# A change to a kernel

A Trainium2 kernel in raw Bass. Each change is traced through the code before it is run; then its result is given, and at the end why.

## The inputs

From the reference program:

~~~python
kernel_name = 'mk_flamingo_gated_d1_seqx_r2_0bf9e9'
~~~

The reference program's inputs, by name, type and shape:

~~~text
x: float32 [16, 256, 1024]
ctx_512: float32 [16, 256, 256]
g_xattn: float32 [1]
g_ffn: float32 [1]
L0_ffn_w_cls: float32 [64, 1024]
L0_ffn_bias: float32 [64]
L0_ffn_w_gate_up: float32 [32, 1024, 1024]
L0_ffn_w_down: float32 [32, 512, 1024]
~~~

## The kernel

This version passes the check below. Parts that the changes do not touch are left out, as marked.

~~~python
from contextlib import ExitStack
import concourse.bass as bass
from concourse import mybir
F32 = mybir.dt.float32
F16 = mybir.dt.float16
I32 = mybir.dt.int32
U32 = mybir.dt.uint32
ALU = mybir.AluOpType
ACT = mybir.ActivationFunctionType
AXX = mybir.AxisListType.X
P = 128
D = 32
G = 4
KV = 8
NH = G * KV
S = 256
T2 = S // P
H = NH * D
KB = H // P
NROUTED = 32
NALL = 64
TOPK = 8
# ... lines 23 to 29 left out
XS_SCALE = 64.0
C_SCALE = 16.0
W_SCALE = 256.0
A_SCALE = 32.0
# ... lines 34 to 44 stand in the diff
    def __init__(self, engine, sem, base=0):
        self.engine, self.sem, self.base, self.n = engine, sem, base, 0
# ... lines 47 to 50 left out
    def wait(self, value=None):
        self.engine.wait_ge(self.sem, self.base + self.n if value is None else value)
    def close(self, steps):
        assert self.n == steps, (self.n, steps)
def gated_block_kernel(nc, x, ctx_512, g_xattn, g_ffn, w_cls, bias, w_gate_up, w_down, out, nb=16, ne=NROUTED):
    ntok = nb * S
    x_v = x.rearrange("b (t p) h -> b p t h", p=P)
    c_v = ctx_512.rearrange("b (t p) h -> b p t h", p=P)
# ... lines 59 to 67 left out
    with ExitStack() as whole:
# ... lines 69 to 73 left out
        psum = whole.enter_context(nc.psum_tensor("psum", [P, 8, 512], F32))
        ident = sb("ident", [P, P], F16)
        spare = sb("spare", [P, 4])
        filled = sb("filled", [1, NROUTED], I32)
        first = ExitStack()
        stack.append(first)
        qd = sb("qd", [P, 2, T2, NH, 3, D], F16)
        qs = sb("qs", [98, 2, NH, S], F16)
        x1 = sb("x1", [P, T2, H])
        xr = sb("xr", [P, T2, H])
        xn = sb("xn", [P, T2, H])
        cx = sb("cx", [P, T2, KV, D])
        kd = sb("kd", [P, T2, KV, 98], F16)
        vd = sb("vd", [P, 2, T2, KV, 98], F16)
        ks = sb("ks", [98, 2, KV, S], F16)
        mx = sb("mx", [P, T2, NH])
# ... lines 90 to 96 left out
        xs = sb("xs", [P, T2, 2, H], F16)
        xt = sb("xt", [P, 2, T2, KB, P], F16)
# ... lines 99 to 102 left out
        rstd = sb("rstd", [P, 2, T2])
        nmr = sb("nmr", [P, 2, T2])
        half = sb("half", [P, T2])
        pbias = sb("pbias", [P, 1])
        recip = sb("recip", [P, T2, G])
        gates = sb("gates", [P, 2])
        tgate = sb("tgate", [P, 2])
# ... lines 110 to 138 left out
        carry = sb("carry", [P, NROUTED])
# ... lines 140 to 158 left out
        ps_s = psum[:, 0:2, :]
# ... lines 160 to 162 left out
        ps_x16 = psum[:, 7, :].bitcast(F16)
# ... lines 164 to 167 left out
        x1_in, cx_in, xr_in = sem("x1_in"), sem("cx_in"), sem("xr_in")
        mrow_in = [sem("mrow_in0"), sem("mrow_in1")]
        x2_out, pairs_out = sem("x2_out"), sem("pairs_out")
        lists_set, lists_out = sem("lists_set"), sem("lists_out")
# ... lines 172 to 176 left out
        dve_order = sem("dve_order")
# ... lines 178 to 183 left out
        nmr_ready = sem("nmr_ready")
        qhi_ready = sem("qhi_ready")
        xn_ready = sem("xn_ready")
        qlo_ready = sem("qlo_ready")
# ... lines 188 to 190 left out
        x_full, x_free = sem("x_full"), sem("x_free")
        s_full, s_free = sem("s_full"), sem("s_free")
        stack_ready = sem("stack_ready")
        mpair_ready = sem("mpair_ready")
# ... lines 195 to 200 left out
        xs_ready = sem("xs_ready")
        lneg_ready, lexp_ready = sem("lneg_ready"), sem("lexp_ready")
        mask_ready = sem("mask_ready")
        entry_ready = sem("entry_ready")
        stage1 = sem("stage1")
        wpair_hi, wpair_lo = sem("wpair_hi"), sem("wpair_lo")
        gt_full, gt_free = sem("gt_full"), sem("gt_free")
        gu_full = sem("gu_full")
# ... lines 209 to 259 stand in the diff
            sp.dma_start(gates[:, 0:1], g_xattn.rearrange("(a b) -> a b", a=1).to_broadcast([P, 1])).then_inc(small_in, 16)
# ... lines 261 to 268 stand in the diff
                if not is_first(b):
                    sp.wait_ge(qlo_ready, 2 * b)
                    sp.wait_ge(kd_ready, b)
                sp.dma_start(x1[:], x_v[b]).then_inc(x1_in, 16)
                sp.dma_start(cx[:], c_v[b].rearrange("p t (k d) -> p t k d", d=D)).then_inc(cx_in, 16)
            def maxima_rows(b, par, hf):
                sp.wait_ge(x_free, fill_m(b, hf))
                hs = hf * NH // 2
                for part in range(2):
                    sp.dma_start(qs[96 + part:97 + part, par, hs:hs + NH // 2, :],
                                 mrow[16 * part:16 * part + 16, hf, :]).then_inc(mrow_in[hf], 16)
            def load_r(b):
# ... lines 281 to 303 stand in the diff
                if not (isinstance(n, int) and n < WRING):
                    sp.wait_ge(wpair_lo, n - WRING + 1)
                if i < FB:
                    for h in range(2):
                        sp.dma_start(wraw[:, r, :].rearrange("p (k h f) -> p k h f", k=KB, h=2)[:, :, h, :],
                                     gu_v[e][:, :, h, i * P:(i + 1) * P]).then_inc(w_in[r], 16)
                else:
                    for h in range(2):
                        sp.dma_start(wraw[:, r, h * 1024:(h + 1) * 1024].rearrange("p (k f) -> p k f", k=FB // 2),
                                     dn_v[e][:, 2 * h:2 * h + 2, (i - FB) * 512:(i - FB + 1) * 512]).then_inc(w_in[r], 16)
            def get_slots(e, par):
# ... lines 315 to 324 stand in the diff
            sp.wait_ge(pairs_out, 16 * nb)
# ... lines 326 to 337 left out
        def _(pool):
# ... lines 339 to 365 left out
            n0 = pool_n[0]
# ... lines 367 to 369 left out
            def power(which, n):
                pool.wait_ge(var_ready, n)
                pool.tensor_tensor(rstd[:, which], veps[:, which], half[:], ALU.pow).then_inc(rstd_ready, 1)
            def norm1(b):
# ... lines 374 to 387 stand in the diff
                        continue
                    u = 2 * kv + tt
                    pool.wait_ge(phi_dve if tt == 0 else phi_act, 8 * b + kv + 1)
                    if not (is_first(b) and kv < 4):
                        pool.wait_ge(v_full, 8 * b + kv - 3)
# ... lines 393 to 425 stand in the diff
            pool.wait_ge(pairs_out, 16 * nb)
            pool.wait_ge(x2_out, 16 * nb)
            pool.memset(xg[:], 0.0).then_inc(pool_order, 1)
            n0 += nb + 1
            pool.wait_ge(pool_order, n0)
# ... lines 431 to 458 left out
        def _(act):
            act.wait_ge(small_in, 64)
# ... lines 461 to 474 stand in the diff
                    act.wait_ge(x_full, of_p(b - 1, "K1"))
                    act.wait_ge(vd_ready, b)
                for c in (0, 2):
                    act.activation(kd[:, :, :, c * D:(c + 1) * D], cx[:], ACT.Copy, scale=C_SCALE).then_inc(khi_ready, 1)
            def hi_x(b):
                act.wait_ge(nmr_ready, nth_norm2(b))
                if not is_first(b):
                    act.wait_ge(x_full, of_r(b - 1, "X3"))
                    act.wait_ge(pairs_out, 16 * b)
# ... lines 484 to 494 stand in the diff
                               ACT.Copy).then_inc(x_free, 1)
            def m_rows(b, hf):
                act.wait_ge(x_full, fill_m(b, hf))
# ... lines 498 to 509 stand in the diff
                    act.activation(lexp[:, t], lg[:, t], ACT.Exp, bias=lneg[:, t:t + 1],
                                   scale=1.0 / (XS_SCALE * W_SCALE)).then_inc(lexp_ready, 1)
# ... lines 512 to 515 left out
            def exps(b, kv):
                for tt in range(2):
                    u = 2 * kv + tt
                    act.wait_ge(t_full, 16 * b + u + 1)
                    if not (is_first(b) and kv < 2):
                        act.wait_ge(*(low_done(b, kv - 2, tt) if kv >= 2 else low_done(b - 1, kv + KV - 2, tt)))
                    act.activation(prob[:, u % 4], ps_t[:, tt], ACT.Exp, bias=pbias[:],
                                   scale=1.0 / (XS_SCALE * C_SCALE * float(D) ** 0.5)).then_inc(t_free, 1)
            def high_probs(b, kv):
                u = 2 * kv + 1
                act.wait_ge(t_free, 16 * b + u + 1)
# ... lines 527 to 569 stand in the diff
                act.wait_ge(w_in[r], 32 * (2 * e + i // WRING + 1))
                if i >= WRING:
                    act.wait_ge(gu_full, 2 * (FB * e + i - WRING + 1))
                elif not is_first(e):
                    if i == 0:
                        act.wait_ge(gu_full, 2 * FB * e)
# ... lines 576 to 581 stand in the diff
                if not (isinstance(n, int) and n < 2):
                    act.wait_ge(a32_ready, n - 1)
                act.activation(sg[:, j % 2], ps_gu[:, j % 2, 0], ACT.Silu, scale=1.0 / (XS_SCALE * W_SCALE)).then_inc(sg_ready, 1)
# ... lines 585 to 590 left out
            def y_out(e, par, m):
# ... lines 592 to 595 left out
                act.activation(ys[:, c, n * 512:(n + 1) * 512], ps_y[:, m % 2], ACT.Copy,
                               scale=slots[:, par, c, 1:2].bitcast(F32)).then_inc(y_free, 1)
            def step2(e, par, last):
# ... lines 599 to 604 left out
                for m in range(8):
                    if m == 0 and not last:
                        split_hi(e + 1, 0)
# ... lines 608 to 615 stand in the diff
            setup = Tally(dve, dve_order)
# ... lines 617 to 631 left out
            def norm_stats(src, which, tally):
                for t in range(T2):
                    for c in range(2):
                        tally.add(dve.bn_stats(stats[:, which, t, c], src[:, t, 512 * c:512 * c + 512]))
                tally.wait()
                carry_wait(tally)
                for t in range(T2):
                    tally.add(dve.bn_aggr(mv[:, which, t], stats[:, which, t]))
# ... lines 640 to 649 stand in the diff
                                            ALU.mult, ALU.add)
                    if t == 0:
                        tally.add(ins)
                ins.then_inc(xn_ready, 1)
            def stats_q(b, tally):
                dve.wait_ge(x1_in, 16 * (b + 1))
                norm_stats(x1, 0, tally)
# ... lines 657 to 662 stand in the diff
                dve.scalar_tensor_tensor(out=kd[:, :, :, D:2 * D].rearrange("p t k d -> p (t k) d"),
                                         in0=cx[:].rearrange("p t k d -> p (t k) d"), scalar=C_SCALE,
                                         in1=kd[:, :, :, 0:D].rearrange("p t k d -> p (t k) d"),
                                         op0=ALU.mult, op1=ALU.subtract).then_inc(kd_ready, 1)
            def keep_k(b, par):
                dve.wait_ge(kd_ready, b + 1)
# ... lines 669 to 684 stand in the diff
                    dve.wait_ge(x_full, fill_m(b - 1, hf))
                src = mx[:, :, hf * 16:hf * 16 + 16]
                link(dve.tensor_scalar(mpair[:, hf, :, 0, :], src, -1.0 / M_SCALE, None, ALU.mult), tally)
                dve.scalar_tensor_tensor(out=mpair[:, hf, :, 1, :], in0=src, scalar=-1.0 / M_SCALE,
                                         in1=mpair[:, hf, :, 0, :], op0=ALU.mult, op1=ALU.subtract).then_inc(mpair_ready, 1)
            def high_probs(b, kv):
                u = 2 * kv
                dve.wait_ge(t_free, 16 * b + u + 1)
                if not (is_first(b) and kv < 4):
                    dve.wait_ge(v_full, 8 * b + kv - 3)
                dve.tensor_copy(phi[:, u % 8], prob[:, u % 4]).then_inc(phi_dve, 1)
            def low_probs(b, kv):
                u = 2 * kv
                dve.wait_ge(phi_dve, 8 * b + kv + 1)
                dve.tensor_tensor(plo[:, u % 8], prob[:, u % 4], phi[:, u % 8], ALU.subtract).then_inc(plo_dve, 1)
            def heads_out(b, kv, tally):
                dve.wait_ge(v_full, 8 * b + kv + 1)
                link(dve.reciprocal(recip[:], ps_v[:, :, :, D]), tally)
                dve.tensor_tensor(at[:, :, G * kv:G * kv + G, :], ps_v[:, :, :, 0:D],
                                  recip[:].unsqueeze(3).to_broadcast([P, T2, G, D]), ALU.mult).then_inc(v_free, 1)
            def residual(b, tally):
                dve.wait_ge(xr_in, 16 * (b + 1))
                dve.wait_ge(v_free, 8 * (b + 1))
                if not is_first(b):
                    dve.wait_ge(x2_out, 16 * b)
                    dve.wait_ge(xs_ready, b)
                dve.scalar_tensor_tensor(out=x2[:].rearrange("p t h -> p (t h)"), in0=at[:].rearrange("p t h d -> p (t h d)"),
                                         scalar=tg_at[:], in1=xr[:].rearrange("p t h -> p (t h)"),
                                         op0=ALU.mult, op1=ALU.add).then_inc(x2_ready, 1)
# ... lines 714 to 720 stand in the diff
                    dve.wait_ge(xhi_ready, 2 * b + t + 1)
                    ins = dve.tensor_tensor(xs[:, t, 1], xn[:, t], xs[:, t, 0], ALU.subtract)
# ... lines 723 to 727 left out
            def router_a(b, tally):
                dve.wait_ge(x_full, of_r(b, "L"))
                dve.tensor_reduce(lg[:], ps_x[:, 0:2 * T2 * NALL].rearrange("p (t a e) -> p t e a", t=T2, a=2),
                                  AXX, ALU.add).then_inc(x_free, 1)
                dve.wait_ge(x_free, of_r(b, "L"))
                link(dve.tensor_reduce(lmax[:], lg[:], AXX, ALU.max), tally)
                dve.tensor_scalar(lneg[:], lmax[:], -1.0 / (XS_SCALE * W_SCALE), None, ALU.mult).then_inc(lneg_ready, 1)
# ... lines 735 to 767 left out
            def router_c(b, tally):
# ... lines 769 to 780 left out
                if not is_first(b):
                    dve.wait_ge(lists_out, 16 * T2 * TOPK * b)
                tally.add(dve.tensor_scalar(dest[:], picked[:, 0], NO_SLOT, None, ALU.add))
                tally.add(dve.tensor_copy(entry[:, :, 1].bitcast(F32), picked[:, 1]))
# ... lines 785 to 868 stand in the diff
                dve.tensor_copy(xgt[:, par, part, :, c * P:(c + 1) * P],
                                ps_g16[u % 2].rearrange("p (k t) -> p k t", k=KB)).then_inc(gt_free, 1)
# ... lines 871 to 883 left out
            def step2(e, par, last):
# ... lines 885 to 889 left out
                if not last:
                    for u in range(8):
                        take_t(e + 1, 1 - par, u)
                    split_lo(e + 1, 0)
# ... lines 894 to 901 stand in the diff
            pe.wait_ge(consts, 2)
            pe.wait_ge(setup_act, 2)
            pe.wait_ge(setup_dve, 3)
            for u in range(2):
                if u:
                    pe.wait_ge(setup_dve, 4)
                for k in range(KB):
                    mm = pe.transpose(ps_x16[:, k * NALL:(k + 1) * NALL], wcpair[:, u, k * P:(k + 1) * P], ident[0:NALL, 0:NALL])
                mm.then_inc(wc_t, 1)
            pe.wait_ge(setup_dve, 5)
# ... lines 912 to 925 stand in the diff
                take_bank(of_p(b, f"Q{kv}"))
                for g in range(G):
                    for t in range(T2):
                        mm = pe.transpose(ps_x16[0:96, g * S + t * P:g * S + (t + 1) * P],
                                          qd[:, par, t, G * kv + g].rearrange("p c d -> p (c d)"), ident[:])
                mm.then_inc(x_full, 1)
            def m_transpose(b, hf):
                pe.wait_ge(mpair_ready, 2 * b + hf + 1)
                take_bank(fill_m(b, hf))
# ... lines 935 to 952 stand in the diff
                for tt in range(2):
                    n = 16 * b + 2 * kv + tt
                    if not (isinstance(n, int) and n < 2):
                        pe.wait_ge(t_free, n - 1)
                    for pr in range(2):
                        h = G * kv + 2 * pr
                        mm = pe.matmul(ps_t[:, tt, 512 * pr:512 * pr + 512], ks[0:98, par, kv, tt * P:(tt + 1) * P],
                                       qs[0:98, par, h:h + 2, :], start=True, stop=True)
                    mm.then_inc(t_full, 1)
            def values(b, par, kv):
# ... lines 963 to 970 left out
                for t in range(T2):
                    for g in range(G):
                        c0 = g * S + t * P
                        for tt in range(2):
# ... lines 975 to 977 left out
                            pe.matmul(ps_v[:, t, g, 0:D], phi[:, r, c0:c0 + P], vd[:, par, tt, kv, D:2 * D],
                                      start=False, stop=False)
# ... lines 980 to 994 stand in the diff
                for t in range(T2):
                    for part in range(2):
                        for k in range(KB):
                            mm = pe.matmul(ps_x[:, t * 2 * NALL:(t + 1) * 2 * NALL], xt[:, part, t, k, :],
# ... lines 999 to 1001 left out
            def counts(b):
# ... lines 1003 to 1008 left out
                pe.matmul(ps_x[:, n:2 * n], tri[:], m1, start=False, stop=True)
# ... lines 1010 to 1048 stand in the diff
            def t_rows(e, us):
                for u in us:
                    c, part = u // 2, u % 2
# ... lines 1052 to 1056 left out
                    for k in range(KB):
                        mm = pe.transpose(ps_g16[u % 2][:, k * P:(k + 1) * P], xg[:, c, part, k * P:(k + 1) * P], ident[:])
# ... lines 1059 to 1134 left out
~~~

## The check

Each version is built for the chip and then run in the instruction-level simulator with its race detector on. The run must end, and the outputs must be finite and agree with the reference within bounds. A version can fail by a data race, a semaphore race, a deadlock, NaN or inf, wrong values, a read of memory that it has not written, or a refusal by the build. The simulator fills memory that was never written with NaN and refuses most reads of bytes that still belong to an earlier tile.

## Change 1, to the kernel above

~~~diff
--- before.py
+++ after.py
@@ -34,11 +34,7 @@
 M_SCALE = 32768.0
 P_LOG = 12
 NO_SLOT = float(1 << 20)
-FILLS_AHEAD = ["K0", "K1", "Q0", "Q1", "Q2", "Q3", "M0", "Q4", "Q5", "Q6", "Q7"]
-FILLS = ["K0", "K1", "Q0", "M1", "Q1", "Q2", "X0", "X1", "X2", "X3", "Q3", "M0", "Q4", "L", "Q5", "Q6", "C", "Q7"]
-FILLS_FIRST = [f for f in FILLS if f[0] not in "XLC"]
-FILLS_LAST = [f for f in FILLS if f[0] in "XLC" or f == "M1"]
-FILLS_BEHIND = [f for f in FILLS if f[0] in "XLC"]
+FILLS = ["K0", "Q0", "X1", "Q1", "M1", "X2", "Q2", "X3", "K1", "Q3", "L", "Q4", "Q5", "M0", "Q6", "Q7", "X0", "C"]
 CHUNKS = FB + 2
 WRING = 3
 class Tally:
@@ -209,51 +205,43 @@
         sg_ready, a32_ready = sem("sg_ready"), sem("a32_ready")
         ahi_ready, alo_ready = sem("ahi_ready"), sem("alo_ready")
         y_full, y_free = sem("y_full"), sem("y_free")
+        def on(b, lag):
+            return not isinstance(b, int) or 0 <= b + lag < nb
+        def at_step(b, n):
+            return isinstance(b, int) and b == n
+        def fills_of(step):
+            lag = {"K": 1, "Q": 1, "M": 1, "X": -2, "L": -2, "C": -2}
+            return [f for f in FILLS if on(step, {"M1": 0, "X0": -1}.get(f, lag[f[0]]))]
         def nth_fill(step, name):
-            if not isinstance(step, int):
-                return len(FILLS_AHEAD) + len(FILLS_FIRST) + len(FILLS) * (step - 1) + FILLS.index(name) + 1
-            if step == -1:
-                return FILLS_AHEAD.index(name) + 1
-            if step == 0:
-                return len(FILLS_AHEAD) + FILLS_FIRST.index(name) + 1
-            base = len(FILLS_AHEAD) + len(FILLS_FIRST) + len(FILLS) * (step - 1)
-            if step < nb - 1:
-                return base + FILLS.index(name) + 1
-            if step == nb - 1:
-                return base + FILLS_LAST.index(name) + 1
-            return base - len(FILLS) + len(FILLS_LAST) + FILLS_BEHIND.index(name) + 1
+            if isinstance(step, int):
+                return sum(len(fills_of(i)) for i in range(-2, step)) + fills_of(step).index(name) + 1
+            return nth_fill(2, name) + len(FILLS) * (step - 2)
         def of_p(b, name):
             return nth_fill(b - 1, name)
         def of_r(b, name):
-            return nth_fill(b + 1, name)
+            return nth_fill(b + 1 if name == "X0" else b + 2, name)
         def fill_m(b, hf):
             return nth_fill(b, "M1") if hf else of_p(b, "M0")
         def nth_norm1(b):
-            return b + 1 if isinstance(b, int) and b < 2 else 2 * b - 1
+            return 2 * b - 2 + (max(0, 3 - b) if isinstance(b, int) else 0)
         def nth_norm2(b):
-            return 2 * b + 4 - (max(0, b - (nb - 3)) if isinstance(b, int) else 0)
+            return 2 * b + 5 - (max(0, b + 4 - nb) if isinstance(b, int) else 0)
         def loops(eng, step):
-            step(0, 0)
-            step(1, 1)
-            with eng.Fori(0, (nb - 4) // 2) as i:
-                step(2 * i + 2, 0)
+            for b in range(-2, 3):
+                step(b, b % 2)
+            with eng.Fori(0, (nb - 6) // 2) as i:
                 step(2 * i + 3, 1)
-            step(nb - 2, 0)
-            step(nb - 1, 1)
-        def has_r(b):
-            return not is_first(b)
-        def has_p(b):
-            return not (isinstance(b, int) and b == nb - 1)
-        def has_a(b):
-            return not (isinstance(b, int) and b >= nb - 2)
+                step(2 * i + 4, 0)
+            for b in range(nb - 3, nb + 3):
+                step(b, b % 2)
+        def is_first(b):
+            return isinstance(b, int) and b == 0
         def loops2(eng, step):
             step(0, 0, False)
             with eng.Fori(0, (ne - 2) // 2) as i:
                 step(2 * i + 1, 1, False)
                 step(2 * i + 2, 0, False)
             step(ne - 1, 1, True)
-        def is_first(b):
-            return isinstance(b, int) and b == 0
         block = whole.enter_context(nc.Block())
         @block.sync
         def _(sp):
@@ -261,8 +249,6 @@
             sp.dma_start(gates[:, 1:2], g_ffn.rearrange("(a b) -> a b", a=1).to_broadcast([P, 1])).then_inc(small_in, 16)
             sp.dma_start(bias_b[:], bias.rearrange("(a b) -> a b", a=1).to_broadcast([P, NALL])).then_inc(small_in, 16)
             sp.dma_start(wcraw, w_cls).then_inc(small_in, 16)
-            sp.dma_start(x1[:], x_v[0]).then_inc(x1_in, 16)
-            sp.dma_start(cx[:], c_v[0].rearrange("p t (k d) -> p t k d", d=D)).then_inc(cx_in, 16)
             sp.wait_ge(consts, 1)
             sp.dma_start(lists_all, empty[:].rearrange("p a w -> p (a w)")).then_inc(lists_set, 16)
             def load_a(b):
@@ -281,23 +267,29 @@
                 if not is_first(b):
                     sp.wait_ge(x2_ready, b)
                 sp.dma_start(xr[:], x_v[b]).then_inc(xr_in, 16)
-            def store(b):
+            def store_x2(b):
                 sp.wait_ge(x2_ready, b + 1)
                 sp.dma_start(o_v[b], x2[:]).then_inc(x2_out, 16)
+            def store_pairs(b):
                 sp.wait_ge(xs_ready, b + 1)
                 sp.dma_start(pairs_v[b], xs[:].rearrange("p t a h -> p t (a h)")).then_inc(pairs_out, 16)
             def step(b, par):
-                if has_a(b):
+                if on(b, 2):
                     load_a(b + 2)
-                maxima_rows(b, par, 1)
-                if has_r(b):
-                    store(b - 1)
-                load_r(b)
-                if has_p(b):
+                if on(b, 0):
+                    maxima_rows(b, par, 1)
+                if on(b, -1):
+                    store_x2(b - 1)
+                if on(b, 0):
+                    load_r(b)
+                if on(b, 1):
                     maxima_rows(b + 1, 1 - par, 0)
-            load_a(1)
-            maxima_rows(0, 0, 0)
-            loops(sp, step)
+                if on(b, -1):
+                    store_pairs(b - 1)
+                if at_step(b, nb - 1):
+                    sp.wait_ge(x_full, of_p(nb - 1, "Q7"))
+                    for i in range(WRING):
+                        weights(0, i)
             def weights(e, i):
                 r = i % WRING
                 n = CHUNKS * e + i
@@ -315,10 +307,7 @@
                 if not (isinstance(e, int) and e < 2):
                     sp.wait_ge(added, 16 * CT * (e - 1))
                 sp.dma_start(slots[:, par], lists_v[e]).then_inc(slots_in[par], 16)
-            sp.wait_ge(x_full, of_p(nb - 1, "Q7"))
-            for i in range(WRING):
-                weights(0, i)
-            store(nb - 1)
+            loops(sp, step)
             sp.wait_ge(lists_out, 16 * T2 * TOPK * nb)
             sp.wait_ge(stage1, 4)
             sp.wait_ge(x2_out, 16 * nb)
@@ -374,14 +363,11 @@
                 power(0, nth_norm1(b))
             def norm2(b):
                 power(1, nth_norm2(b))
-            def low_q(b, par):
-                if not (isinstance(b, int) and b < 2):
-                    pool.wait_ge(x_full, of_p(b - 2, "Q7"))
-                for t in range(T2):
-                    pool.wait_ge(qhi_ready, 4 * b + 2 * t + 2)
-                    pool.wait_ge(xn_ready, nth_norm1(b))
-                    pool.tensor_tensor(qd[:, par, t, :, 2, :], xn[:, t].rearrange("p (h d) -> p h d", d=D),
-                                       qd[:, par, t, :, 0, :], ALU.subtract).then_inc(qlo_ready, 1)
+            def low_q(b, par, t):
+                pool.wait_ge(qhi_ready, 4 * b + 2 * t + 2)
+                pool.wait_ge(xn_ready, nth_norm1(b))
+                pool.tensor_tensor(qd[:, par, t, :, 2, :], xn[:, t].rearrange("p (h d) -> p h d", d=D),
+                                   qd[:, par, t, :, 0, :], ALU.subtract).then_inc(qlo_ready, 1)
             def low_probs(b, kv):
                 for tt in range(2):
                     if tt == 0 and kv % 2 == 0:
@@ -393,33 +379,28 @@
                     pool.tensor_tensor(plo[:, u % 8], prob[:, u % 4], phi[:, u % 8], ALU.subtract).then_inc(plo_pool, 1)
             def scatter(b, n0, n1):
                 if n0 == 0:
+                    if is_first(b):
+                        pool.wait_ge(lists_set, 16)
                     pool.wait_ge(entry_ready, b + 1)
                     carry_wait(b)
-                for n in range(n0, n1):
+                for n in range(n0, min(n1, T2 * TOPK)):
                     pool.indirect_dma_start(
                         out=lists, out_offset=bass.IndirectOffsetOnAxis(ap=dest[:, n:n + 1].bitcast(U32), axis=0),
                         in_=entry[:, n, :], in_offset=None, bounds_check=NROUTED * CAP - 1,
                         oob_is_err=False).then_inc(lists_out, 16)
             def step(b, par):
                 for kv in range(KV):
-                    if kv == 1 and has_r(b):
+                    if on(b, 0):
+                        low_probs(b, kv)
+                    if kv == 0 and on(b, 2):
+                        norm1(b + 2)
+                    if kv == 3 and on(b, -1):
                         norm2(b - 1)
-                    if kv == 3 and has_a(b):
-                        norm1(b + 2)
-                    low_probs(b, kv)
-                    if kv == 4 and has_a(b):
-                        low_q(b + 2, par)
-                    if not (isinstance(b, int) and b < 2):
-                        scatter(b - 2, 2 * kv, 2 * kv + 2)
-            norm1(0)
-            low_q(0, 0)
-            norm1(1)
-            low_q(1, 1)
-            pool.wait_ge(lists_set, 16)
+                    if kv in (2, 4) and on(b, 2):
+                        low_q(b + 2, par, kv // 4)
+                    if on(b, -3):
+                        scatter(b - 3, 3 * kv, 3 * kv + 3)
             loops(pool, step)
-            norm2(nb - 1)
-            for b in (nb - 2, nb - 1):
-                scatter(b, 0, T2 * TOPK)
             pool.wait_ge(lists_out, 16 * T2 * TOPK * nb)
             pool.memset(slots[:], 0).then_inc(stage1, 1)
             pool.wait_ge(stage1, 4)
@@ -461,14 +442,14 @@
             act.activation(tgate[:], gates[:], ACT.Tanh).then_inc(setup_act, 1)
             act.activation(wcpair[:, 0, :], wcraw, ACT.Copy, scale=W_SCALE).then_inc(setup_act, 1)
             act.wait_ge(consts, 2)
-            def hi_q(b, par):
-                act.wait_ge(nmr_ready, nth_norm1(b))
-                if not (isinstance(b, int) and b < 2):
-                    act.wait_ge(x_full, of_p(b - 2, "Q7"))
-                for t in range(T2):
-                    for c in range(2):
-                        act.activation(qd[:, par, t, :, c, :], x1[:, t].rearrange("p (h d) -> p h d", d=D), ACT.Identity,
-                                       scale=rstd[:, 0, t:t + 1], bias=nmr[:, 0, t:t + 1]).then_inc(qhi_ready, 1)
+            def hi_q(b, par, t):
+                if t == 0:
+                    act.wait_ge(nmr_ready, nth_norm1(b))
+                    if not (isinstance(b, int) and b < 2):
+                        act.wait_ge(x_full, of_p(b - 2, "Q7"))
+                for c in range(2):
+                    act.activation(qd[:, par, t, :, c, :], x1[:, t].rearrange("p (h d) -> p h d", d=D), ACT.Identity,
+                                   scale=rstd[:, 0, t:t + 1], bias=nmr[:, 0, t:t + 1]).then_inc(qhi_ready, 1)
             def hi_k(b):
                 act.wait_ge(cx_in, 16 * (b + 1))
                 if not is_first(b):
@@ -484,11 +465,10 @@
                 for t in range(T2):
                     act.activation(xs[:, t, 0, :], x2[:, t], ACT.Identity, scale=rstd[:, 1, t:t + 1],
                                    bias=nmr[:, 1, t:t + 1]).then_inc(xhi_ready, 1)
-            def k_stack(b, par):
-                for u in range(2):
-                    act.wait_ge(x_full, of_p(b, f"K{u}"))
-                    act.activation(ks[0:96, par, 4 * u:4 * u + 4, :].rearrange("p k s -> p (k s)"), ps_x16[0:96, :],
-                                   ACT.Copy).then_inc(x_free, 1)
+            def k_stack(b, par, u):
+                act.wait_ge(x_full, of_p(b, f"K{u}"))
+                act.activation(ks[0:96, par, 4 * u:4 * u + 4, :].rearrange("p k s -> p (k s)"), ps_x16[0:96, :],
+                               ACT.Copy).then_inc(x_free, 1)
             def q_stack(b, par, kv):
                 act.wait_ge(x_full, of_p(b, f"Q{kv}"))
                 act.activation(qs[0:96, par, G * kv:G * kv + G, :].rearrange("p k s -> p (k s)"), ps_x16[0:96, :],
@@ -498,12 +478,10 @@
                 if not is_first(b):
                     act.wait_ge(mrow_in[hf], 32 * b)
                 act.activation(mrow[:, hf, :], ps_x16[0:32, 0:S], ACT.Copy).then_inc(x_free, 1)
-            def x_stack(b):
-                for u in range(4):
-                    t, part = u // 2, u % 2
-                    act.wait_ge(x_full, of_r(b, f"X{u}"))
-                    act.activation(xt[:, part, t].rearrange("p k s -> p (k s)"), ps_x16[:, :],
-                                   ACT.Copy).then_inc(x_free, 1)
+            def x_stack(b, u):
+                act.wait_ge(x_full, of_r(b, f"X{u}"))
+                act.activation(xt[:, u % 2, u // 2].rearrange("p k s -> p (k s)"), ps_x16[:, :],
+                               ACT.Copy).then_inc(x_free, 1)
             def router_exp(b):
                 act.wait_ge(lneg_ready, b + 1)
                 for t in range(T2):
@@ -527,43 +505,6 @@
                 if not (is_first(b) and kv < 4):
                     act.wait_ge(v_full, 8 * b + kv - 3)
                 act.activation(phi[:, u % 8], prob[:, u % 4], ACT.Copy).then_inc(phi_act, 1)
-            def step(b, par):
-                for kv in range(KV):
-                    exps(b, kv)
-                    if kv == 0 and has_p(b):
-                        k_stack(b + 1, 1 - par)
-                    if kv == 1:
-                        m_rows(b, 1)
-                    if kv == 3 and has_r(b):
-                        x_stack(b - 1)
-                    if kv == 4 and has_p(b):
-                        m_rows(b + 1, 0)
-                    if has_p(b):
-                        q_stack(b + 1, 1 - par, kv)
-                    high_probs(b, kv)
-                    if kv == 2 and has_r(b):
-                        hi_x(b - 1)
-                    if kv == 4 and has_a(b):
-                        hi_q(b + 2, par)
-                        hi_k(b + 2)
-                    if kv == 5 and has_r(b):
-                        router_exp(b - 1)
-            hi_q(0, 0)
-            hi_k(0)
-            k_stack(0, 0)
-            for kv in range(KV):
-                if kv == 4:
-                    m_rows(0, 0)
-                q_stack(0, 0, kv)
-            hi_q(1, 1)
-            hi_k(1)
-            loops(act, step)
-            hi_x(nb - 1)
-            x_stack(nb - 1)
-            router_exp(nb - 1)
-            act.wait_ge(lexp_ready, 2 * nb)
-            act.activation(tgate[:, 0:1], pbias[:], ACT.Copy).then_inc(stage1, 1)
-            act.wait_ge(stage1, 4)
             def split_hi(e, i):
                 n = CHUNKS * e + i
                 r = i % WRING
@@ -576,6 +517,38 @@
                     else:
                         act.wait_ge(y_full, 8 * e - 8 + 4 * i)
                 act.activation(wpair[:, r, 0], wraw[:, r], ACT.Copy, scale=W_SCALE).then_inc(wpair_hi, 1)
+            def step(b, par):
+                for kv in range(KV):
+                    if kv in (0, 3) and on(b, 1):
+                        k_stack(b + 1, 1 - par, kv // 3)
+                    if on(b, 0):
+                        exps(b, kv)
+                    if on(b, 1):
+                        q_stack(b + 1, 1 - par, kv)
+                    if on(b, 0):
+                        high_probs(b, kv)
+                    if kv == 1 and on(b, 0):
+                        m_rows(b, 1)
+                    if kv < 3 and on(b, -2):
+                        x_stack(b - 2, kv + 1)
+                    if kv in (1, 2) and on(b, 2):
+                        hi_q(b + 2, par, kv - 1)
+                    if kv == 4 and on(b, -2):
+                        router_exp(b - 2)
+                    if kv == 4 and on(b, -1):
+                        hi_x(b - 1)
+                    if kv == 4 and on(b, 2):
+                        hi_k(b + 2)
+                    if kv == 5 and on(b, 1):
+                        m_rows(b + 1, 0)
+                    if kv == 7 and on(b, -1):
+                        x_stack(b - 1, 0)
+                    if kv in (4, 5) and at_step(b, nb):
+                        split_hi(0, kv - 4)
+            loops(act, step)
+            act.wait_ge(lexp_ready, 2 * nb)
+            act.activation(tgate[:, 0:1], pbias[:], ACT.Copy).then_inc(stage1, 1)
+            act.wait_ge(stage1, 4)
             def silu(e, j):
                 n = FB * e + j
                 act.wait_ge(gu_full, 2 * n + 1)
@@ -608,8 +581,6 @@
                     if m == 4 and not last:
                         split_hi(e + 1, 1)
                     y_out(e, par, m)
-            split_hi(0, 0)
-            split_hi(0, 1)
             loops2(act, step2)
         @block.vector
         def _(dve):
@@ -640,10 +611,11 @@
                 tally.wait()
                 scale = XS_SCALE ** -2
                 dve.tensor_scalar(veps[:, which], mv[:, which, :, 1], scale, LN_EPS * scale, ALU.mult, ALU.add).then_inc(var_ready, 1)
-            def norm_apply(src, which, n, tally):
+            def norm_shift(which, n):
                 dve.wait_ge(rstd_ready, n)
                 dve.scalar_tensor_tensor(out=nmr[:, which], in0=mv[:, which, :, 0], scalar=-1.0, in1=rstd[:, which],
                                          op0=ALU.mult, op1=ALU.mult).then_inc(nmr_ready, 1)
+            def norm_apply(src, which, n, tally):
                 dve.wait_ge(nmr_ready, n)
                 for t in range(T2):
                     ins = dve.tensor_scalar(xn[:, t], src[:, t], rstd[:, which, t:t + 1], nmr[:, which, t:t + 1],
@@ -657,6 +629,7 @@
             def apply_q(b, tally):
                 if not is_first(b):
                     dve.wait_ge(qlo_ready, 2 * b)
+                norm_shift(0, nth_norm1(b))
                 norm_apply(x1, 0, nth_norm1(b), tally)
             def low_k(b):
                 dve.wait_ge(khi_ready, 2 * b + 2)
@@ -669,16 +642,15 @@
                 if not (isinstance(b, int) and b < 2):
                     dve.wait_ge(v_full, 8 * (b - 1))
                 dve.tensor_copy(vd[:, par].rearrange("p t k d -> p (t k d)"), kd[:].rearrange("p t k d -> p (t k d)")).then_inc(vd_ready, 1)
-            def maxima(b, kv):
-                for t in range(T2):
-                    for pr in range(2):
-                        n = 32 * b + 4 * kv + 2 * t + pr
-                        dve.wait_ge(s_full, n + 1)
-                        if kv % 4 == 0 and t == 0 and pr == 0 and not is_first(b):
-                            dve.wait_ge(mpair_ready, 2 * b + kv // 4 - 1)
-                        h = G * kv + 2 * pr
-                        dve.tensor_reduce(mx[:, t, h:h + 2], ps_s[:, pr].rearrange("p (h s) -> p h s", h=2),
-                                          AXX, ALU.max).then_inc(s_free, 1)
+            def maxima(b, kv, t):
+                for pr in range(2):
+                    n = 32 * b + 4 * kv + 2 * t + pr
+                    dve.wait_ge(s_full, n + 1)
+                    if kv % 4 == 0 and t == 0 and pr == 0 and not is_first(b):
+                        dve.wait_ge(mpair_ready, 2 * b + kv // 4 - 1)
+                    h = G * kv + 2 * pr
+                    dve.tensor_reduce(mx[:, t, h:h + 2], ps_s[:, pr].rearrange("p (h s) -> p h s", h=2),
+                                      AXX, ALU.max).then_inc(s_free, 1)
             def max_pairs(b, hf, tally):
                 dve.wait_ge(s_free, 32 * b + 16 * (hf + 1))
                 if not is_first(b):
@@ -714,7 +686,7 @@
                 dve.wait_ge(x2_ready, b + 1)
                 norm_stats(x2, 1, tally)
             def low_x(b, tally):
-                dve.wait_ge(qlo_ready, 2 * min(b + 3, nb) if isinstance(b, int) else 2 * (b + 3))
+                dve.wait_ge(qlo_ready, 2 * min(b + 4, nb) if isinstance(b, int) else 2 * (b + 4))
                 norm_apply(x2, 1, nth_norm2(b), tally)
                 dve.wait_ge(xn_ready, nth_norm2(b))
                 for t in range(T2):
@@ -785,84 +757,69 @@
                 link(dve.tensor_copy(entry[:, :, 0], token[:].rearrange("p t k -> p (t k)")), tally)
                 dve.tensor_scalar(token[:], token[:], float(S), None, ALU.add).then_inc(entry_ready, 1)
                 dve.wait_ge(entry_ready, b + 1)
-            N_STATS, N_APPLY, N_RESIDUAL, N_LOW_X, N_PAIRS, N_OUT, N_RA, N_RB, N_RC = 7, 1, 7, 2, 1, 1, 1, 23, 11
-            N_R = N_RESIDUAL + N_LOW_X + N_RA + N_RB + N_RC
-            N_AHEAD = 2 * (N_STATS + N_APPLY) + N_PAIRS
-            N_FIRST = N_STATS + N_APPLY + 2 * N_PAIRS + (KV - 1) * N_OUT
-            N_FULL = N_STATS + N_APPLY + 2 * N_PAIRS + KV * N_OUT + N_R
+            N_A, N_PAIRS, N_OUT, N_R1, N_R2 = 8, 1, 1, 9, 35
+            def own(b):
+                return (N_A * on(b, 2) + N_PAIRS * (on(b, 0) + on(b, 1)) + N_OUT * (3 * on(b, -1) + 5 * on(b, 0))
+                        + N_R1 * on(b, -1) + N_R2 * on(b, -2))
             def orders(b):
-                if is_first(b):
-                    return N_AHEAD
-                n = N_AHEAD + N_FIRST + N_FULL * (b - 1)
                 if isinstance(b, int):
-                    n -= max(0, b - (nb - 2)) * (N_STATS + N_APPLY) + max(0, b - (nb - 1)) * N_PAIRS
-                return n
-            def step(b, par):
-                tally = Tally(dve, dve_order, orders(b))
-                for kv in range(KV):
-                    if kv == 0:
-                        max_pairs(b, 1, tally)
-                    if kv == 5 and has_r(b):
-                        router_a(b - 1, tally)
-                    high_probs(b, kv)
-                    if kv % 2 == 0:
-                        low_probs(b, kv)
-                    if kv == 4 and has_p(b):
-                        max_pairs(b + 1, 0, tally)
-                    if kv == 7 and has_r(b):
-                        router_c(b - 1, tally)
-                    if kv == 1 and has_r(b):
-                        residual(b - 1, tally)
-                    if kv > 0:
-                        heads_out(b, kv - 1, tally)
-                    elif has_r(b):
-                        heads_out(b - 1, KV - 1, tally)
-                    if kv == 6 and has_r(b):
-                        router_b(b - 1, tally)
-                    if has_p(b):
-                        maxima(b + 1, kv)
-                    if kv == 2:
-                        if has_r(b):
-                            low_x(b - 1, tally)
-                        if has_p(b):
-                            keep_k(b + 1, 1 - par)
-                    if kv == 3 and has_a(b):
-                        stats_q(b + 2, tally)
-                    if kv == 4 and has_a(b):
-                        apply_q(b + 2, tally)
-                        low_k(b + 2)
-                tally.close(N_FULL - (0 if has_a(b) else N_STATS + N_APPLY) - (0 if has_p(b) else N_PAIRS)
-                            - (0 if has_r(b) else N_R + N_OUT))
-            tally = Tally(dve, dve_order, 0)
-            stats_q(0, tally)
-            apply_q(0, tally)
-            low_k(0)
-            for kv in range(KV):
-                maxima(0, kv)
-                if kv == 3:
-                    max_pairs(0, 0, tally)
-            keep_k(0, 0)
-            stats_q(1, tally)
-            apply_q(1, tally)
-            low_k(1)
-            tally.close(N_AHEAD)
-            loops(dve, step)
-            tally = Tally(dve, dve_order, orders(nb))
-            heads_out(nb - 1, KV - 1, tally)
-            residual(nb - 1, tally)
-            low_x(nb - 1, tally)
-            router_a(nb - 1, tally)
-            router_b(nb - 1, tally)
-            router_c(nb - 1, tally)
-            dve.wait_ge(x_free, of_r(nb - 1, "C"))
-            dve.tensor_copy(filled[:], carry[0:1, :]).then_inc(stage1, 1)
-            dve.wait_ge(stage1, 4)
+                    return sum(own(i) for i in range(-2, b))
+                return orders(3) + own(3) * (b - 3)
             def split_lo(e, i):
                 n = CHUNKS * e + i
                 r = i % WRING
                 dve.wait_ge(wpair_hi, n + 1)
                 dve.scalar_tensor_tensor(out=wpair[:, r, 1], in0=wraw[:, r], scalar=W_SCALE, in1=wpair[:, r, 0],
                                          op0=ALU.mult, op1=ALU.subtract).then_inc(wpair_lo, 1)
+            def step(b, par):
+                tally = Tally(dve, dve_order, orders(b))
+                def scored(kv, t):
+                    if kv == 0 and on(b, 0):
+                        maxima(b, KV - 1, t)
+                    if kv > 0 and on(b, 1):
+                        maxima(b + 1, kv - 1, t)
+                for kv in range(KV):
+                    scored(kv, 0)
+                    if kv < 3 and on(b, -1):
+                        heads_out(b - 1, kv + 5, tally)
+                    if kv >= 3 and on(b, 0):
+                        heads_out(b, kv - 3, tally)
+                    if on(b, 0):
+                        high_probs(b, kv)
+                        if kv % 2 == 0:
+                            low_probs(b, kv)
+                    scored(kv, 1)
+                    if kv == 0 and on(b, 0):
+                        max_pairs(b, 1, tally)
+                    if kv == 0 and on(b, 2):
+                        stats_q(b + 2, tally)
+                    if kv == 1 and on(b, 2):
+                        apply_q(b + 2, tally)
+                    if kv == 2 and on(b, -1):
+                        residual(b - 1, tally)
+                    if kv == 3 and on(b, -2):
+                        router_a(b - 2, tally)
+                    if kv == 3 and on(b, 1):
+                        keep_k(b + 1, 1 - par)
+                    if kv == 4 and on(b, -1):
+                        norm_shift(1, nth_norm2(b - 1))
+                    if kv == 4 and on(b, 1):
+                        max_pairs(b + 1, 0, tally)
+                    if kv == 5 and on(b, -2):
+                        router_b(b - 2, tally)
+                    if kv == 5 and on(b, 2):
+                        low_k(b + 2)
+                    if kv == 6 and on(b, -1):
+                        low_x(b - 1, tally)
+                    if kv == 7 and on(b, -2):
+                        router_c(b - 2, tally)
+                    if kv in (4, 5) and at_step(b, nb):
+                        split_lo(0, kv - 4)
+                tally.close(own(b))
+            loops(dve, step)
+            dve.wait_ge(x_free, of_r(nb - 1, "C"))
+            dve.tensor_copy(filled[:], carry[0:1, :]).then_inc(stage1, 1)
+            dve.wait_ge(stage1, 4)
             def take_t(e, par, u):
                 c, part = u // 2, u % 2
                 dve.wait_ge(gt_full, 8 * e + u + 1)
@@ -894,8 +851,6 @@
                     split_lo(e + 1, 1)
             for u in range(8):
                 take_t(0, 0, u)
-            split_lo(0, 0)
-            split_lo(0, 1)
             loops2(dve, step2)
         @block.tensor
         def _(pe):
@@ -912,14 +867,13 @@
             def take_bank(n):
                 if not (isinstance(n, int) and n == 1):
                     pe.wait_ge(x_free, n - 1)
-            def k_transpose(b):
+            def k_transpose(b, u):
                 pe.wait_ge(kd_ready, b + 1)
-                for u in range(2):
-                    take_bank(of_p(b, f"K{u}"))
-                    for k in range(4):
-                        for t in range(T2):
-                            mm = pe.transpose(ps_x16[0:96, k * S + t * P:k * S + (t + 1) * P], kd[:, t, 4 * u + k, 0:96], ident[:])
-                    mm.then_inc(x_full, 1)
+                take_bank(of_p(b, f"K{u}"))
+                for k in range(4):
+                    for t in range(T2):
+                        mm = pe.transpose(ps_x16[0:96, k * S + t * P:k * S + (t + 1) * P], kd[:, t, 4 * u + k, 0:96], ident[:])
+                mm.then_inc(x_full, 1)
             def q_transpose(b, par, kv):
                 if kv == 0:
                     pe.wait_ge(qlo_ready, 2 * (b + 1))
@@ -935,18 +889,18 @@
                 for t in range(T2):
                     mm = pe.transpose(ps_x16[0:32, t * P:(t + 1) * P], mpair[:, hf, t].rearrange("p a h -> p (a h)"), ident[:])
                 mm.then_inc(x_full, 1)
-            def scores(b, par, kv):
-                pe.wait_ge(x_free, of_p(b, f"Q{kv}"))
-                for t in range(T2):
-                    for pr in range(2):
-                        n = 32 * b + 4 * kv + 2 * t + pr
-                        if not (isinstance(n, int) and n < 2):
-                            pe.wait_ge(s_free, n - 1)
-                        for i in range(2):
-                            h = G * kv + 2 * pr + i
-                            mm = pe.matmul(ps_s[:, pr, i * S:(i + 1) * S], qs[0:96, par, h, t * P:(t + 1) * P],
-                                           ks[0:96, par, kv, :], start=True, stop=True)
-                        mm.then_inc(s_full, 1)
+            def scores(b, par, kv, t):
+                if t == 0:
+                    pe.wait_ge(x_free, of_p(b, f"Q{kv}"))
+                for pr in range(2):
+                    n = 32 * b + 4 * kv + 2 * t + pr
+                    if not (isinstance(n, int) and n < 2):
+                        pe.wait_ge(s_free, n - 1)
+                    for i in range(2):
+                        h = G * kv + 2 * pr + i
+                        mm = pe.matmul(ps_s[:, pr, i * S:(i + 1) * S], qs[0:96, par, h, t * P:(t + 1) * P],
+                                       ks[0:96, par, kv, :], start=True, stop=True)
+                    mm.then_inc(s_full, 1)
             def scores_t(b, par, kv):
                 if kv % 4 == 0:
                     pe.wait_ge(mrow_in[kv // 4], 32 * (b + 1))
@@ -980,15 +934,13 @@
                             mm = pe.matmul(ps_v[:, t, g, :], plo[:, r, c0:c0 + P], vd[:, par, tt, kv, 64:97],
                                            start=False, stop=(tt == 1))
                 mm.then_inc(v_full, 1)
-            def x_transpose(b, us):
-                for u in us:
-                    t, part = u // 2, u % 2
-                    if u == 0:
-                        pe.wait_ge(xs_ready, b + 1)
-                    take_bank(of_r(b, f"X{u}"))
-                    for k in range(KB):
-                        mm = pe.transpose(ps_x16[:, k * P:(k + 1) * P], xs[:, t, part, k * P:(k + 1) * P], ident[:])
-                    mm.then_inc(x_full, 1)
+            def x_transpose(b, u):
+                if u == 0:
+                    pe.wait_ge(xs_ready, b + 1)
+                take_bank(of_r(b, f"X{u}"))
+                for k in range(KB):
+                    mm = pe.transpose(ps_x16[:, k * P:(k + 1) * P], xs[:, u // 2, u % 2, k * P:(k + 1) * P], ident[:])
+                mm.then_inc(x_full, 1)
             def logits(b):
                 pe.wait_ge(x_free, of_r(b, "X3"))
                 take_bank(of_r(b, "L"))
@@ -1010,39 +962,39 @@
                 pe.matmul(ps_x[:, 2 * n:3 * n], ones[:], m0, start=True, stop=False)
                 pe.matmul(ps_x[:, 2 * n:3 * n], ones[:], m1, start=False, stop=True).then_inc(x_full, 1)
             def step(b, par):
+                def scored(kv, t):
+                    if kv == 0 and on(b, 0):
+                        scores(b, par, KV - 1, t)
+                    if kv > 0 and on(b, 1):
+                        scores(b + 1, 1 - par, kv - 1, t)
                 for kv in range(KV):
-                    scores_t(b, par, kv)
-                    if kv == 0 and has_p(b):
-                        k_transpose(b + 1)
-                    if kv == 1:
+                    if kv in (0, 3) and on(b, 1):
+                        k_transpose(b + 1, kv // 3)
+                    if on(b, 0):
+                        scores_t(b, par, kv)
+                    scored(kv, 0)
+                    if on(b, 1):
+                        q_transpose(b + 1, 1 - par, kv)
+                    if kv == 0 and on(b, -2):
+                        x_transpose(b - 2, 1)
+                    if kv < 2 and on(b, -1):
+                        values(b - 1, 1 - par, kv + KV - 2)
+                    if kv >= 2 and on(b, 0):
+                        values(b, par, kv - 2)
+                    if kv == 1 and on(b, 0):
                         m_transpose(b, 1)
-                    if kv == 3 and has_r(b):
-                        x_transpose(b - 1, range(4))
-                    if kv == 4 and has_p(b):
+                    if kv in (1, 2) and on(b, -2):
+                        x_transpose(b - 2, kv + 1)
+                    if kv == 3 and on(b, -2):
+                        logits(b - 2)
+                    if kv == 5 and on(b, 1):
                         m_transpose(b + 1, 0)
-                    if has_p(b):
-                        q_transpose(b + 1, 1 - par, kv)
-                    if kv > 0:
-                        values(b, par, kv - 1)
-                    elif has_r(b):
-                        values(b - 1, 1 - par, KV - 1)
-                    if has_p(b):
-                        scores(b + 1, 1 - par, kv)
-                    if kv == 4 and has_r(b):
-                        logits(b - 1)
-                    if kv == 6 and has_r(b):
-                        counts(b - 1)
-            k_transpose(0)
-            for kv in range(KV):
-                if kv == 4:
-                    m_transpose(0, 0)
-                q_transpose(0, 0, kv)
-                scores(0, 0, kv)
+                    if kv == 7 and on(b, -1):
+                        x_transpose(b - 1, 0)
+                    scored(kv, 1)
+                    if kv == 7 and on(b, -2):
+                        counts(b - 2)
             loops(pe, step)
-            values(nb - 1, 1, KV - 1)
-            x_transpose(nb - 1, range(4))
-            logits(nb - 1)
-            counts(nb - 1)
             pe.wait_ge(x_free, of_r(nb - 1, "C"))
             pe.transpose(ps_x16[0:32, 0:P], ident[:, 0:32], ident[:]).then_inc(stage1, 1)
             pe.wait_ge(stage1, 4)
~~~

### Trace

1. The hunks, in order.
- `FILLS`: one 18-entry order for PSUM bank 7.
- `on`, `at_step`, `fills_of`, `nth_fill`, `of_r`, `nth_norm*`, `loops`: new counting, steps -2 to nb+2.
- SP: first loads folded into `step`; `store` split in two; weight loads into `wraw` moved to step nb-1.
- Pool: `low_q` per t, its `x_full` wait removed; `scatter` now lags 3; `pool.wait_ge(lists_set, 16)` moved into `scatter`.
- ACT: `hi_q`, `k_stack`, `x_stack` split; `split_hi(0, ..)` moved to step nb.
- DVE: `norm_shift` split off; `maxima` per t; new order and tallies; `split_lo(0, ..)` moved to step nb.
- PE: transposes and scores split; `values` lags 2, router work lags 2.

2. Which steps are Python integers? With nb=16, `for b in range(-2, 3)` gives -2..2. `Fori(0, 5)` gives `2 * i + 3` and `2 * i + 4`, that is 3..12, with b not an int. The last range gives 13..18. Parities agree: -2 is 0, 3 is 1, 4 is 0, 13 is 1. The steps are contiguous.

3. Does the PE issue order equal `FILLS`? One full step gives kv0: K0, Q0, X1; kv1: Q1, M1, X2; kv2: Q2, X3; kv3: K1, Q3, L; kv4: Q4; kv5: Q5, M0; kv6: Q6; kv7: Q7, X0, C. That is the list. ACT drains K0, Q0, X1, Q1, M1, X2, Q2, X3, K1, Q3, then Q4, Q5, M0, Q6, Q7, X0, with DVE taking L and C. `take_bank` waits `x_free` n-1, so bank 7 has one user at a time. The lags in `fills_of` match the guards. For symbolic steps the base is `nth_fill(2, name)`; step 2 is full because `on(2, -2)` holds, and the backward references printed (`of_p(b - 2, "Q7")` at step 3) reach only step 2. Closed.

4. Norm counts. Pool order: norm1(0)=1, norm1(1)=2, norm1(2)=3, norm1(3)=4, norm2(0)=5, norm1(4)=6, norm2(1)=7. The formulas give 1, 2, 3, 4 and 6 for norm1, and 5 and 7 for norm2. At the end, step 13 runs norm1(15)=28 and norm2(12)=29; norm2(13) is 31-1=30. DVE raises `var_ready` (kv0, kv2), `nmr_ready` (kv1, kv4) and `xn_ready` (kv1, kv6) in that alternation.

5. DVE tallies. `N_A` 8 is 7+1, `N_R1` 9 is 7+2, `N_R2` 35 is 1+23+11. `heads_out` runs three times for b-1 and five times for b, as `own` counts. `norm_shift` adds none. `orders(3) + own(3) * (b - 3)` continues correctly.

6. `low_q` lost its wait on Q7 of b-2. Can Pool overwrite `qd` while PE reads it? It waits `qhi_ready` 4b+2t+2, and ACT raised that only after `act.wait_ge(x_full, of_p(b - 2, "Q7"))`. Closed. `xn` is guarded both ways: `low_x` at step s waits `qlo_ready` 2(s+3), covering `low_q(s + 2)`; `apply_q` waits 2b.

7. `xs` and `xt`. `hi_x(b - 1)` at kv4 waits X3 of b-2, transposed at kv2 of that step, and `pairs_out`. X0 of b-1 at kv7 waits `xs_ready` b, raised at kv6. `x_stack(b - 1, 0)` overwrites `xt` after `logits(b - 2)`; its `x_full` comes from a later PE matmul, and the Trainium skill's TensorE page states that matmuls complete in program order. Closed.

8. Deadlock at kv3/kv4? PE kv3 needs `v_free` from `heads_out(b, 0)`, which follows `maxima` t=0, whose scores PE issued just before. L needs Q3 drained by ACT. Q4 needs `router_a`, which follows `maxima` t=1, issued by PE at the end of kv3. `max_pairs(b + 1, 0)` at kv4 follows its last `maxima`; M0 is at kv5. SP meets M1, x2, M0, xs at kv1, kv2, kv5, kv6. No cycle appears.

9. Early weights. `wraw` loads wait for Q7 of nb-1, the last `qd` reader. `split_hi(0, ..)` at step nb writes `wpair` before the `stage1` barrier. Its placement is in left-out lines, so no conclusion is drawn; ACT has by then waited `t_full` of the last scores, so the score operands are finished.

10. The `lists_set` wait. The writer is SP: `sp.dma_start(lists_all, empty[:]...).then_inc(lists_set, 16)`, which initialises the DRAM lists. The second writer is Pool's `indirect_dma_start(out=lists, ...)`. Before the change Pool executed an unconditional `pool.wait_ge(lists_set, 16)` ahead of its loop. Now it stands under `if is_first(b):` inside `scatter`. When is that true? `is_first` requires `isinstance(b, int) and b == 0`. `scatter(b - 3, ...)` is guarded by `on(b, -3)`:
- steps -2..2: b-3 is -5..-1, so it is not emitted;
- step 3: would scatter block 0, but this is `2 * i + 3` in the `Fori`; b-3 is an expression, so `is_first` is False;
- steps 13..18: integers 10..15, never 0.

The wait is therefore never emitted on any path.

11. Does something else order the two writes? `entry_ready` and the `lists_out` wait concern the router's buffers and earlier scatters. SP issued the initialising DMA before its x loads, and Pool does depend on those loads through DVE. But the DMA page of the Trainium skill says completion is not FIFO per issuing engine; only the completion semaphore orders a dependent DMA. SP itself never waits on `lists_set` in the printed lines. `carry_wait` and Pool lines 339 to 365 are left out; a hidden wait there is not assumed, and the explicit wait it would duplicate was needed before. The scatters write entries inside the area filled by `lists_all`, so a DRAM write-after-write remains unordered.

12. Forecast. Bank order, norm counts, tallies and parities close. The fault is the wait guarded by an integer test for a block that occurs only inside the symbolic loop. In time the initialisation probably lands long before step 3, so values would look right, but the race detector should see two DRAM writes that nothing orders. A data race is expected, with the hidden `carry_wait` as the main doubt.

Verdict before the run: it fails with a data race (chance of passing: 14 in 100).

### Result

The version passed the check.

## Why change 1 passed

A near version failed with a data race:

~~~text
RaceCondition: Single-core race (core 0)
WRITE(xn) without proper synchronization with prior op READ(xn) which is Pool instruction #52, but this WRITE is only synchronized with Pool instructions through #51.
Prior Instruction I-606 :  PL TensorTensor wait:S[xn_ready]>=4 out=[dt.float16@qd_set+9280:[[12288, 128], [96, 32], [1, 32]]] in=[dt.float32@xn_set+1024:[[2048, 128], [1, 1024]], dt.float16@qd_set+9216:[[12288, 128], [96, 32], [1, 32]]] op=AluOpType.subtract  update:S[qlo_ready]++1
[cut]
~~~

From that version to this one:

~~~diff
--- before.py
+++ after.py
@@ -687,5 +687,5 @@
                 norm_stats(x2, 1, tally)
             def low_x(b, tally):
-                dve.wait_ge(qlo_ready, 2 * min(b + 3, nb) if isinstance(b, int) else 2 * (b + 3))
+                dve.wait_ge(qlo_ready, 2 * min(b + 4, nb) if isinstance(b, int) else 2 * (b + 4))
                 norm_apply(x2, 1, nth_norm2(b), tally)
                 dve.wait_ge(xn_ready, nth_norm2(b))
~~~

One place where this change could break was the shared `xn` buffer. Formerly DVE ran `low_x(b - 1)` at kv2, ahead of Pool's `low_q(b + 2, par)` at kv4, so the newest reader was one block older. Now `low_x` runs at kv6, after `if kv in (2, 4) and on(b, 2)`. For `low_x(b)`, in step b+1, the newest reader is `low_q(b + 3)`. Each block adds two to `qlo_ready`, so the wait must be 2(b+4): `2 * min(b + 4, nb)`, or `2 * (b + 4)` in the loop.

The near version kept b+3. Its message names a Pool subtract waiting `xn_ready` 4. Since `nth_norm1(3)` is 4, and `xn_set+1024` is the second half, this is likely `low_q(3, 1, 1)`, the eighth increment. The unnamed write is likely `norm_apply` in `low_x(0)`, which waited only for 6. The first half was probably covered anyway: `norm_shift` needs Pool's kv3 `norm2`, issued after the kv2 `low_q`. The second half at kv4 had nothing but the `qlo_ready` wait.

The clamp to `nb` serves the last blocks, where no later `low_q` exists. The rule, no overwrite before the last reader's increment, comes from the code and the message.

The trace in hindsight. Step 6 had the deciding point right: 2(s+3) covers `low_q(s + 2)`. The forecast failed at steps 11 and 12. Step 10's observation stands: on the printed lines `if is_first(b):` in `scatter` is never true, so `pool.wait_ge(lists_set, 16)` is not emitted. Step 11 called the two writes unordered from the chip's DMA completion rule in the Trainium skill, and step 12 took it that the detector should see this. That rule does not say what the simulator's detector tracks. Step 11 also used only part of the rule: a semaphore increment lands only after every earlier write from its SDMA engine, and a 128-partition load runs on all 16 engines, so the full count of a later x load may itself show that the initialising write has landed.

One printed fact should have lowered the certainty. The x loads now follow `sp.dma_start(lists_all, ...)` on SP, with Pool reached from them through DVE. Whether this explains the silence no run shows. Whether the initialising write is ordered on the chip is not settled by the pass.

Step 11's remark that the explicit wait "was needed before" was also unproved.

To carry over. When a writer of a shared buffer moves past another engine's reader in a pipelined step, recount the semaphore value for the newest reader now ahead of it. A wait lost behind an integer-only test is a reason to doubt the chip's order, but not by itself proof that the simulator reports a race.
